# A change to a kernel

A Trainium2 kernel in raw Bass. Each change is traced through the code before it is run; then its result is given, and at the end why.

## The kernel

This version passes the check below. Parts that the changes do not touch are left out, as marked.

~~~python
from collections import deque, namedtuple
from contextlib import ExitStack
import numpy as np
import concourse.bass as bass
from concourse import mybir
F32 = mybir.dt.float32
F32R = mybir.dt.float32r
ALU = mybir.AluOpType
ACT = mybir.ActivationFunctionType
AX = mybir.AxisListType
P = 128
SEQS, TOK, DIM = 8, 128, 256
KC = DIM // P
ALL = SEQS * TOK
HALF = ALL // 2
EPS = 1e-5
HEADS, DK, SLOTS = 16, 128, 64
PAIRS = HEADS // 2
# ... lines 19 to 21 left out
QUAD = 32
C_TRI, C_TRIS, C_ID, C_COS, C_SIN, C_ONE, C_FREQ, C_BEFORE, C_LOW_W, C_LOW_U = 0, 128, 256, 384, 512, 640, 641, 645, 709, 710
C_ALL = C_LOW_U + 1
# ... lines 25 to 42 left out
FILLS = [("QK", 0), ("SN", 0), ("ST", 0), ("QK", 1), ("SN", 1), ("QK", 2), ("QK", 3), ("VG", 0), ("QK", 4),
    ("QK", 5), ("VG", 1), ("VG", 2), ("QK", 6), ("VG", 3), ("ST", 1), ("VG", 4), ("VG", 5), ("QK", 7), ("VG", 6),
    ("VG", 7), ("CS", 0), ("CS", 1)]
NFILL = len(FILLS)
NDRAIN = NFILL - 2
PLACE = {f: n for n, f in enumerate(FILLS)}
# ... lines 49 to 54 stand in the diff
        return 4 * (PAIRS - 2) + LAST_ORDER.index((i, g))
    return 4 * i + g
def at(i, g, back=0):
# ... lines 58 to 69 left out
COUNTS = {"QK": 8, "ST": 2, "SN": 2, "VG": 8, "CS": 2}
PE_ORDER = [("A", 0), ("QK", 0), ("A", 1), ("E", 0), ("SN", 0), ("ST", 0), ("A", 2), ("E", 1), ("QK", 1), ("E", 2),
    ("T", 0), ("A", 3), ("W", 0), ("SN", 1), ("QK", 2), ("T", 1), ("QK", 3), ("O", 0), ("E", 3), ("VG", 0),
# ... lines 73 to 83 stand in the diff
    ("OT", 3), ("VG", 6), ("VG", 7), ("CS", 0), ("CS", 1)]
POOL_ORDER = [("QK", 0), ("VGLO", 0), ("E", 0), ("E", 1), ("WO", 0), ("QK", 1), ("E", 2), ("QK", 2), ("SUM", 0),
    ("MS", 0), ("E", 3), ("QK", 3), ("SN", 0), ("SUM", 1), ("MS", 1), ("QK", 4), ("WOLO", 0), ("SUM", 2),
    ("SUM", 3), ("MS", 2), ("QK", 5), ("MS", 3), ("SN", 1), ("QK", 6), ("QK", 7), ("QKLO", 0)]
H_PE = [("U", 0, -1), ("TURN", 1, -1), ("QK", 0, -1), ("QK", 1, -1), ("U", 1, -1), ("VG", 0, -1), ("VG", 1, -1),
    ("VG", 2, -1), ("VG", 3, -1), ("VG", 4, -1), ("QK", 2, -1), ("SN", 0, -1), ("SN", 1, -1), ("QK", 3, -1),
    ("VG", 5, -1), ("ST", 0, -1), ("ST", 1, -1), ("VG", 6, -1), ("QK", 4, -1), ("QK", 5, -1), ("QK", 6, -1),
    ("A", 0, 0), ("QK", 7, -1), ("VG", 7, -1), ("E", 0, 0), ("CS", 0, -1), ("A", 1, 0), ("QK", 0, 0), ("SN", 0, 0),
    ("A", 2, 0), ("E", 1, 0), ("ST", 0, 0), ("T", 0, 0), ("QK", 1, 0), ("E", 2, 0), ("CS", 1, -1), ("A", 3, 0),
    ("W", 0, 0), ("SN", 1, 0), ("T", 1, 0), ("QK", 2, 0), ("E", 3, 0), ("QK", 3, 0), ("O", 0, 0), ("W", 1, 0),
    ("T", 2, 0), ("VG", 0, 0), ("QK", 4, 0), ("O", 1, 0), ("W", 2, 0), ("T", 3, 0), ("QK", 5, 0), ("OT", 0, 0),
# ... lines 95 to 118 stand in the diff
    ("SUM", 2, 0), ("MS", 0, 0), ("E", 3, 0), ("QK", 3, 0), ("MS", 1, 0), ("QK", 4, 0), ("MS", 2, 0), ("SUM", 3, 0),
    ("QK", 5, 0), ("QK", 6, 0), ("MS", 3, 0), ("SN", 0, 0), ("SN", 1, 0), ("QKLO", 0, 0), ("QK", 7, 0)]
PROJECTING = {"QK", "VG", "ST", "SN", "CS", "W2P", "VGHI", "VGLO", "QKHI", "QKLO"}
# ... lines 122 to 130 left out
    return any(step in ("6VG", "U", "GT") for step, n in names[names.index(("6CS", 0)):names.index(("6CS", 1))])
def shared_banks():
    before, last = {}, {"E": ("Y", 3, PAIRS - 3), "T": ("OT", 3, PAIRS - 3)}
    for step, n, b in X_PE_START:
        if step in LAST_TWO and LAST_TWO[step][0] in ("E", "Y", "T", "OT"):
# ... lines 136 to 141 left out
def head_plan():
    plan, last = {}, dict.fromkeys(range(8))
    for step, n, i in head_steps(H_PE):
        if step in FILLING:
            place = len(plan)
            number = place % 8 if place < SPREAD else place % 2
# ... lines 148 to 152 left out
def every_turn(engine, head, run, banks, extra=(), before=lambda step, n, i: None):
    plan = head_plan()
    for step, n, i in head_steps(head):
        before(step, n, i)
        if step in dict(extra):
# ... lines 158 to 162 left out
        run(i, attend=True)
    def last_two(step, n, i, ps=None):
        run(i, attend=True, only=[(step, n)], given=ps)
# ... lines 166 to 172 left out
class Norm:
    def __init__(self, nc, ctx, banks, xs, hn, ht_hi, ht_lo, ident, name):
        sb = lambda n, s: ctx.enter_context(nc.sbuf_tensor(f"{name}_{n}", s, F32))
        sem = lambda n: ctx.enter_context(nc.semaphore(f"{name}_{n}"))
        self.banks, self.xs, self.hn, self.ht_hi, self.ht_lo, self.ident = banks, xs, hn, ht_hi, ht_lo, ident
# ... lines 178 to 186 left out
    def vector_variance(self, dve, half):
# ... lines 188 to 191 left out
        dve.wait_ge(self.mv_done, 4 * half + 4)
        dve.tensor_scalar(self.var_eps[:, seqs, 0], self.mv[:, seqs, 1], EPS, None, ALU.add).then_inc(self.var_done, 1)
    def vector_norm(self, dve, half):
        dve.wait_ge(self.rstd_done, half + 1)
        for b in range(4 * half, 4 * half + 4):
            dve.tensor_scalar(self.hn[:, b, :], self.xs[:, b, :], self.mv[:, b, 0:1], self.rstd[:, b, 0:1],
                              ALU.subtract, ALU.mult).then_inc(self.hn_done, 1)
    def pool(self, pool):
        pool.memset(self.minus_half[:, :], -0.5).then_inc(self.half_set, 1)
        pool.wait_ge(self.half_set, 1)
        for half in range(2):
            seqs = slice(4 * half, 4 * half + 4)
            pool.wait_ge(self.var_done, half + 1)
            pool.tensor_tensor(self.rstd[:, seqs, 0], self.var_eps[:, seqs, 0], self.minus_half[:, seqs], ALU.pow).then_inc(self.rstd_done, 1)
    def tensor(self, pe, half, between=lambda half: None):
        for b in range(4):
            pe.wait_ge(self.hn_done, 4 * half + b + 1)
# ... lines 209 to 215 left out
    def scalar(self, act, half):
        for n in range(2 * half, 2 * half + 2):
            kc = n % 2
            act.wait_ge(self.turned, n + 1)
            act.activation(self.ht_hi[:, kc, half * HALF:(half + 1) * HALF], self.banks[n][:, :], ACT.Copy).then_inc(self.hi_done, 1)
    def vector_low(self, dve, half):
        for n in range(2 * half, 2 * half + 2):
            kc = n % 2
            cols = slice(half * HALF, (half + 1) * HALF)
            dve.wait_ge(self.hi_done, n + 1)
            dve.tensor_tensor(self.ht_lo[:, kc, cols], self.banks[n][:, :], self.ht_hi[:, kc, cols].bitcast(F32),
                              ALU.subtract).then_inc(self.lo_done, 1)
# ... lines 228 to 230 left out
class Rotary:
    def __init__(self, nc, ctx, con):
        sb = lambda n, s: ctx.enter_context(nc.sbuf_tensor(f"rotary_{n}", s, F32))
        sem = lambda n: ctx.enter_context(nc.semaphore(f"rotary_{n}"))
        self.con, self.pos = con, sb("pos", [P, SEQS, 2])
# ... lines 236 to 238 left out
    def vector_angles(self, dve):
# ... lines 240 to 242 left out
        for c in range(SEQS):
            dve.tensor_tensor(angle[:, 0, c, :].rearrange("p (a f) -> p a f", a=2), pos[:, c, :].unsqueeze(2).to_broadcast([P, 2, 2]),
                              freq, ALU.mult).then_inc(table, 1)
        n = SEQS
        dve.wait_ge(table, n)
        dve.tensor_scalar(angle[:, 1, :, :], angle[:, 0, :, :], np.pi / 2, None, ALU.add).then_inc(table, 1)
        dve.wait_ge(table, n + 1)
        dve.tensor_scalar(turns_[:, :, :, :], angle[:, :, :, :], 1 / TWO_PI, ROUNDER, ALU.mult, ALU.add).then_inc(table, 1)
        dve.wait_ge(table, n + 2)
        dve.tensor_scalar(turns_[:, :, :, :], turns_[:, :, :, :], ROUNDER, None, ALU.subtract).then_inc(table, 1)
        dve.wait_ge(table, n + 3)
        dve.scalar_tensor_tensor(out=angle[:, :, :, :], in0=turns_[:, :, :, :], scalar=-TWO_PI_HI, in1=angle[:, :, :, :],
                                 op0=ALU.mult, op1=ALU.add).then_inc(table, 1)
        dve.wait_ge(table, n + 4)
        dve.scalar_tensor_tensor(out=angle[:, :, :, :], in0=turns_[:, :, :, :], scalar=-(TWO_PI - TWO_PI_HI), in1=angle[:, :, :, :],
                                 op0=ALU.mult, op1=ALU.add).then_inc(table, 1)
# ... lines 259 to 263 left out
    def vector_tables(self, dve):
        cos, sin, trig = self.cos, self.sin, self.trig
        dve.wait_ge(self.trig_done, 1)
        for c in range(2):
            dve.tensor_copy(cos[:, :, :, c], trig[:, 1, :, :]).then_inc(self.tables_done, 1)
            dve.tensor_scalar(sin[:, :, :, c], trig[:, 0, :, :], 2.0 * c - 1.0, None, ALU.mult).then_inc(self.tables_done, 1)
        dve.wait_ge(self.tables_done, 4)
SlotAttention = namedtuple("SlotAttention", "sync tensor vector scalar gpsimd projections_done late_done wait_drained done_with finished places")
def slot_attention(nc, ctx, banks, xs, hn, ht_hi, ht_lo, con, rotary, early, x_in, a):
    tri, tris = con[:, C_TRI:C_TRI + TOK], con[:, C_TRIS:C_TRIS + TOK]
    ident, cos, sin = con[:, C_ID:C_ID + P], con[:, C_COS:C_COS + TOK], con[:, C_SIN:C_SIN + TOK]
    def sb(name, shape, dt=F32):
        return ctx.enter_context(nc.sbuf_tensor("sa_" + name, shape, dt))
    def sem(name):
        return ctx.enter_context(nc.semaphore("sa_" + name))
# ... lines 279 to 285 stand in the diff
    log_cs = sb("log_cs", [P, 2, HALF])
    places["late"] = nc.sbuf_base
    vg_hi, vg_lo = sb("vg_hi", [P, KC, 512], F32R), sb("vg_lo", [P, KC, 512], F32R)
    qk_hi, qk_lo = sb("qk_hi", [P, KC, 512], F32R), sb("qk_lo", [P, KC, 512], F32R)
    rope_cos, rope_sin = sb("rope_cos", [P, 2, HALF]), sb("rope_sin", [P, 2, HALF])
# ... lines 291 to 293 left out
    places["rest"] = nc.sbuf_base
    v, gate = sb("v", [P, SEQS, 2 * DK]), sb("gate", [P, SEQS, 2 * DK])
# ... lines 296 to 302 stand in the diff
    blank = junk[:, 0, :]
    wo_raw, wo = sb("wo_raw", [P, 2, DIM]), sb("wo", [P, 2, DIM])
# ... lines 305 to 308 left out
    ss, msq, rms = sb("ss", [P, 2, 4]), sb("msq", [P, 2, 4]), sb("rms", [P, 2, 4])
    minus_half, stats2, var2 = sb("minus_half", [P, 4]), sb("stats2", [P, SEQS, 6]), sb("var2", [P, SEQS])
# ... lines 311 to 319 stand in the diff
    fill, drain, summed = sem("fill"), sem("drain"), sem("summed")
    fill_apart = {n: sem("fill_" + n) for n in COUNTS}
    drain_apart = {n: sem("drain_" + n) for n in COUNTS if n != "CS"}
    def qk_split(r):
        return r + QUARTERS
    def wait_filled(engine, r, f):
        if apart(r, f):
            engine.wait_ge(fill_apart[f[0]], count_apart(r, f))
        else:
            engine.wait_ge(fill, filled(r, f))
# ... lines 330 to 348 left out
    def sync(sp):
# ... lines 350 to 358 left out
        sp.dma_start(con[:, C_COS:C_ALL], a["constants"][:, C_COS:C_ALL]).then_inc(con_in, 16)
        sp.dma_start(vg_raw[:, :, :], a["wvg"][0]).then_inc(vg_in, 16)
        sp.dma_start(ws2_raw[:, :, :], a["ws2"]).then_inc(ws2_in, 16)
        sp.dma_start(con[:, 0:C_ID], a["constants"][:, 0:C_ID]).then_inc(tri_in, 16)
# ... lines 363 to 378 left out
        sp.wait_ge(wo_scaled, PAIRS)
        sp.dma_start(wo_raw[:, :, :], a["wo"][PAIRS - 1]).then_inc(wo_in, 16)
    def tensor(pe):
# ... lines 382 to 387 left out
        def slot_inputs(half):
            pe.wait_ge(ws1_lo_done, 1)
            pe.wait_ge(norm.hi_done, 2 * half + 2)
            pe.wait_ge(norm.lo_done, 2 * half + 2)
            cols = slice(half * HALF, (half + 1) * HALF)
            for kc in range(KC):
                mm = split_product(pe, banks[4 + half][:, :], ws1_hi[:, kc, :], ws1_lo[:, kc, :],
                                   ht_hi[:, kc, cols], ht_lo[:, kc, cols], kc == 0, kc == KC - 1)
            mm.then_inc(u_ready, 1)
# ... lines 397 to 400 left out
        norm.tensor(pe, 0, between=lambda half: keep_clocked(1))
# ... lines 402 to 407 left out
        def run(i, attend, only=(), given=None):
            r = i + 1
            for step, n in only or turns(PE_ORDER, i):
# ... lines 411 to 504 left out
                elif step == "QK":
                    c, j = n // 4, n % 4
                    if not attend:
                        pe.wait_ge(norm.lo_done, 2 * c + 2)
# ... lines 509 to 512 left out
                    cols, w = slice(c * HALF, (c + 1) * HALF), slice(j * DK, (j + 1) * DK)
# ... lines 514 to 517 left out
                elif step == "VG":
                    if not attend:
                        pe.wait_ge(norm.lo_done, 2 * (n // 4) + 2)
                    if n == 0:
                        pe.wait_ge(vg_lo_done, r + 1)
                    cols = slice(n * TOK, (n + 1) * TOK)
                    for kc in range(KC):
                        mm = split_product(pe, ps[:, :], ht_hi[:, kc, cols], ht_lo[:, kc, cols],
                                           vg_hi[:, kc, :], vg_lo[:, kc, :], kc == 0, kc == KC - 1)
# ... lines 527 to 539 stand in the diff
                                       ws2_pair[:, :], start=True, stop=True)
                    mm.then_inc(filling, 1)
                elif step == "CS":
                    if not attend:
# ... lines 544 to 548 left out
        def head_waits(step, n, i):
            if step in FILLING:
                number, previous = plan[step, n, i]
# ... lines 552 to 558 stand in the diff
                wait_drained(pe, *last_fill(number))
        return every_turn(pe, H_PE, run, banks, {"TURN": lambda n: norm.tensor(pe, n), "U": slot_inputs}, before=head_waits)
    def vector(dve):
# ... lines 562 to 568 left out
        norm.vector_stats(dve, x_in, 2)
        norm.vector_norm(dve, 0)
        norm.vector_stats(dve, x_in, 3)
        norm.vector_variance(dve, 1)
        dve.wait_ge(ws1_hi_done, 1)
# ... lines 574 to 592 stand in the diff
                g, s = n, buffer_of(i, n, 2) if step in GROUPED else n % 2
                draining = drain_apart[step] if step in FILLING and apart(r, (step, n)) else drain
                if step in FILLING:
                    ps = banks[PLACE[step, n] % 2] if given is None else given
                    wait_filled(dve, r, (step, n))
                if step == "A":
# ... lines 599 to 602 left out
                    dve.tensor_tensor(att[:, s, :, :], bank(ps_a, 0, 512, 4),
                                      tris.unsqueeze(1).to_broadcast([P, 4, TOK]), ALU.mult).then_inc(masked, 1)
                elif step == "E":
# ... lines 606 to 608 left out
                    dve.tensor_tensor(okb[:, s, :, :], bank(ps_e, 0, 256, 4),
                                      enz[:, 2 * g:2 * g + 2, :].rearrange("p b (h m) -> p (b h) m", h=2), ALU.mult).then_inc(scaled, 1)
# ... lines 611 to 629 left out
                elif step == "OT":
                    dve.wait_ge(ogt_done, at(i, g))
                    dve.wait_ge(y_ready, at(i, g, 2))
                    dve.tensor_tensor(ogt_lo[:, s, :, :], bank(ps_t, 0, 512, 4), ogt_hi[:, s, :, :].bitcast(F32),
                                      ALU.subtract).then_inc(ogt_lo_done, 1)
                elif step == "Y":
                    dve.wait_ge(y_ready, at(i, g))
                    dve.wait_ge(added, at(i, g, 1))
                    dve.tensor_tensor(xs[:, 2 * g:2 * g + 2, :], bank(ps_y, 0, 512, 2), xs[:, 2 * g:2 * g + 2, :],
                                      ALU.add).then_inc(added, 1)
                elif step == "N2":
# ... lines 641 to 647 left out
                    dve.tensor_scalar(var2[:, 2 * g:2 * g + 2], early["mv"][:, 2 * g:2 * g + 2, 1], EPS, None, ALU.add).then_inc(var2_done, 1)
                elif step == "QK":
# ... lines 650 to 656 left out
                    dve.tensor_tensor(rs[0:64], psv[64:128], sin4[64:128], ALU.mult)
                    dve.tensor_tensor(rs[64:128], psv[0:64], sin4[0:64], ALU.mult).then_inc(draining, 1)
                elif step == "VG":
                    dve.wait_ge(th_done, 8 * r + n + 1)
                    if attend:
# ... lines 662 to 667 stand in the diff
                        dve.wait_ge(done, 2 * r + n - 1)
# ... lines 669 to 675 stand in the diff
        act.sem_inc(wo_hi_done, 1)
        act.preload_act_table_set("exp_and_others")
        act.wait_ge(ws1_in, 16)
        act.activation(ws1_hi[:, :, :], ws1_raw[:, :, :], ACT.Copy).then_inc(ws1_hi_done, 1)
        norm.scalar(act, 0)
        def query_weights(j):
            w = slice(j * DK, (j + 1) * DK)
            if j == 0:
                act.wait_ge(qk_in, 16)
            act.activation(qk_hi[:, :, w], qk_raw[:, :, w], ACT.Copy).then_inc(qk_hi_done, 1)
# ... lines 686 to 694 stand in the diff
        def run(i, attend, only=(), given=None):
            r = i + 1
            for step, n in only or turns(ACT_ORDER, i):
                g, s = n, buffer_of(i, n, 2) if step in GROUPED else n % 2
                if (step, n) == ("CS", 0) or (step, n) == ("CS", 1) and isinstance(r, int) and r == PAIRS - 1 and apart_sums():
                    act.preload_act_table_set("natural_log_exp_and_others")
                if step in ("VG", "CS"):
                    ps = banks[PLACE[step, n] % 2] if given is None else given
# ... lines 703 to 713 stand in the diff
                    act.activation(vg_hi[:, :, :], vg_raw[:, :, :], ACT.Copy).then_inc(vg_hi_done, 1)
                elif step == "QKHI":
                    act.wait_ge(qk_in, 16 * r + 32)
                    wait_filled(act, r, ("QK", 7))
                    act.activation(qk_hi[:, :, :], qk_raw[:, :, :], ACT.Copy).then_inc(qk_hi_done, 1)
# ... lines 719 to 726 left out
                elif step == "T":
                    act.wait_ge(t_ready, at(i, g))
                    act.wait_ge(w_ready, at(i, g, 2))
                    act.activation(qet[:, s, :, :], bank(ps_t, 0, 256, 2), ACT.Copy).then_inc(qet_done, 1)
# ... lines 731 to 738 left out
                elif step == "OT":
                    act.wait_ge(ot_ready, at(i, g))
                    act.wait_ge(y_ready, at(i, g, 2))
                    act.activation(ogt_hi[:, s, :, :], bank(ps_t, 0, 512, 4), ACT.Copy).then_inc(ogt_done, 1)
                elif step == "WOHI":
# ... lines 744 to 746 left out
                    act.activation(wo_hi[:, wo_set(i), :, :], wo[:, :, :], ACT.Copy).then_inc(wo_hi_done, 1)
                elif step == "VG":
                    if attend:
                        act.wait_ge(o_ready, at(i, n // 2))
                    act.activation(v[:, n, :], ps[:, 0:256], ACT.Copy).then_inc(v_done, 1)
# ... lines 752 to 754 left out
                elif step == "ST":
                    wait_drained(act, r, ("ST", n))
                    if attend:
                        act.wait_ge(w_ready, at(i, 2 * n + 1))
                    cols = slice(n * HALF, (n + 1) * HALF)
                    act.activation(es_t[:, cols], st[:, n, :], ACT.Exp).then_inc(es_t_done, 1)
                elif step == "SN":
# ... lines 762 to 767 left out
                    if attend:
                        wait_filled(act, i, ("CS", n))
                    act.activation(es_hi[:, n, :].rearrange("p (b m) -> p b m", b=4), es[:, 4 * n:4 * n + 4, :],
                                   ACT.Copy).then_inc(es_hi_done, 1)
                elif step == "CS":
# ... lines 773 to 779 left out
                    act.activation(enz[:, 4 * n:4 * n + 4, :], log_cs[:, n, :].rearrange("p (b m) -> p b m", b=4),
                                   ACT.Exp, scale=-1.0).then_inc(enz_done, 1)
                    if n == 1:
# ... lines 783 to 789 stand in the diff
        pool.sem_inc(wo_scaled, 1)
        pool.sem_inc(wo_lo_done, 1)
        norm.pool(pool)
        for j in range(QUARTERS):
            w = slice(j * DK, (j + 1) * DK)
            pool.wait_ge(qk_hi_done, j + 1)
            pool.tensor_tensor(qk_lo[:, :, w], qk_raw[:, :, w], qk_hi[:, :, w].bitcast(F32), ALU.subtract).then_inc(qk_lo_done, 1)
        pool.memset(minus_half[:, :], -0.5).then_inc(half_set, 1)
        pool.wait_ge(vg_hi_done, 1)
        pool.tensor_tensor(vg_lo[:, :, :], vg_raw[:, :, :], vg_hi[:, :, :].bitcast(F32), ALU.subtract).then_inc(vg_lo_done, 1)
        pool.wait_ge(gnorm_in, 16)
        pool.tensor_scalar(half_gnorm[:, :], gnorm[:, :], 0.5 * EPS ** -0.5, None, ALU.mult).then_inc(half_set, 1)
        pool.wait_ge(half_set, 2)
        def run(i, attend, only=(), given=None):
            r = i + 1
            for step, n in only or turns(POOL_ORDER, i):
                g, s = n, buffer_of(i, n, 2) if step in GROUPED else n % 2
                if step == "QK":
# ... lines 808 to 811 left out
                    pool.tensor_tensor(dst[:, h, c * HALF:(c + 1) * HALF], rope_cos[:, s, :], rope_sin[:, s, :],
                                       ALU.add).then_inc(roped, 1)
                elif step == "E":
# ... lines 815 to 817 left out
                    pool.tensor_tensor(qe[:, s, :, :], ex[:, s, :, :],
                                       enz[:, 2 * g:2 * g + 2, :].rearrange("p b (h m) -> p (b h) m", h=2), ALU.mult).then_inc(qe_done, 1)
                elif step == "SUM":
                    pool.wait_ge(exp_done, at(i, g))
                    pool.wait_ge(msq_done, at(i, g, 4))
                    pool.tensor_tensor(total2[:, buffer_of(i, g, 4), :], total[:, buffer_of(i, g, 4), :], total[:, buffer_of(i, g, 4), :], ALU.mult).then_inc(total2_done, 1)
                elif step == "MS":
# ... lines 825 to 827 left out
                    pool.tensor_tensor(msq[:, s, :], total2[:, buffer_of(i, g, 4), :], ss[:, s, :], ALU.add).then_inc(msq_done, 1)
# ... lines 829 to 831 left out
                elif step == "SN":
                    pool.wait_ge(es_hi_done, 2 * r + n + 1)
                    if attend:
                        wait_filled(pool, i, ("CS", n))
                    pool.tensor_tensor(es_lo[:, n, :].rearrange("p (b m) -> p b m", b=4), es[:, 4 * n:4 * n + 4, :],
                                       es_hi[:, n, :].bitcast(F32).rearrange("p (b m) -> p b m", b=4), ALU.subtract).then_inc(es_lo_done, 1)
                elif step == "WO":
# ... lines 839 to 841 left out
                    pool.tensor_tensor(wo[:, :, :], wo_raw[:, :, :], half_gnorm[:, 0:1].unsqueeze(2).to_broadcast([P, 2, DIM]),
                                       ALU.mult).then_inc(wo_scaled, 1)
                elif step == "WOLO":
# ... lines 845 to 847 left out
                    pool.tensor_tensor(wo_lo[:, wo_set(i), :, :], wo[:, :, :], wo_hi[:, wo_set(i), :, :].bitcast(F32), ALU.subtract).then_inc(wo_lo_done, 1)
# ... lines 849 to 852 left out
                elif step == "VGLO":
                    pool.wait_ge(vg_hi_done, r + 1)
                    pool.tensor_tensor(vg_lo[:, :, :], vg_raw[:, :, :], vg_hi[:, :, :].bitcast(F32), ALU.subtract).then_inc(vg_lo_done, 1)
                elif step == "QKLO":
                    pool.wait_ge(qk_hi_done, qk_split(r + 1))
                    pool.tensor_tensor(qk_lo[:, :, :], qk_raw[:, :, :], qk_hi[:, :, :].bitcast(F32), ALU.subtract).then_inc(qk_lo_done, 1)
        return every_turn(pool, H_POOL, run, banks)
    def projections_done(engine):
        for f in [(step, 1) for step in ("ST", "SN", "CS")] + [(step, n - 1) for step, n in LATE.items() if n]:
            wait_filled(engine, PAIRS - 1, f)
            wait_drained(engine, PAIRS - 1, f)
        engine.wait_ge(enz_done, 2 * PAIRS)
        engine.wait_ge(es_t_done, 2 * PAIRS)
        engine.wait_ge(qk_lo_done, qk_split(PAIRS - 1))
        engine.wait_ge(vg_lo_done, PAIRS)
        engine.wait_ge(roped, 8 * (PAIRS - 1) + LATE["QK"])
    def late_done(engine):
        for step in LATE:
            wait_filled(engine, PAIRS - 1, (step, 7))
            wait_drained(engine, PAIRS - 1, (step, 7))
        engine.wait_ge(roped, 8 * PAIRS)
    done_with = {0: (summed, 2 * PAIRS - 3), 1: (summed, 2 * PAIRS - 2), 2: (masked, at(PAIRS - 1, 3)), 3: (added, at(PAIRS - 1, 3)),
                 4: (ogt_lo_done, at(PAIRS - 1, 3)), 5: (w2_done, at(PAIRS - 1, 3))}
    return SlotAttention(sync, tensor, vector, scalar, gpsimd, projections_done, late_done, wait_drained, done_with, (added, at(PAIRS - 1, 3)), places)
# ... lines 877 to 906 left out
X_PE_END = [("L2", 0, 6), ("U", 1, 5), ("U", 2, 5), ("T", 0, 5), ("L2", 1, 6), ("AV", 0, 6), ("L1", 0, 7),
# ... lines 908 to 911 left out
    ("OUT", 0, 7), ("Y", 0, 6), ("T", 2, 6), ("U", 4, 6), ("Y", 1, 6), ("T", 3, 6), ("HT", 0, 7), ("Y", 2, 6),
    ("GT", 0, 7), ("U", 1, 7), ("Y", 3, 6), ("T", 4, 6), ("U", 2, 7), ("T", 0, 7), ("U", 3, 7), ("T", 1, 7),
    ("Y", 4, 6), ("U", 4, 7), ("T", 2, 7), ("Y", 0, 7), ("Y", 1, 7), ("T", 3, 7), ("Y", 2, 7), ("T", 4, 7),
    ("Y", 3, 7), ("Y", 4, 7)]
# ... lines 916 to 935 stand in the diff
    ("R", 1, 6), ("R", 2, 6), ("DV", 0, 7), ("GT", 0, 6), ("T", 4, 5), ("U", 1, 6), ("DV", 1, 7), ("U", 2, 6),
    ("T", 0, 6), ("Y", 0, 5), ("T", 1, 6), ("OUT", 0, 7), ("S3", 0, 7), ("U", 3, 6), ("HN", 0, 7), ("T", 2, 6),
    ("HT", 0, 7), ("U", 4, 6), ("T", 3, 6), ("R", 0, 7), ("R", 1, 7), ("R", 2, 7), ("GT", 0, 7), ("T", 4, 6),
# ... lines 939 to 1005 left out
    for step, n in table:
# ... lines 1007 to 1009 left out
def bank_plan():
    free, plan = deque([(0, None), (1, None)]), {}
    for turn in TURNS:
        for step, n, b in steps_of(PE_TABLES, turn):
            if (step, n) in FREED:
                free.append((FREED[step, n], None))
            if step in FILLERS:
                for part in parts_of(step, n):
                    number, before = free.popleft()
# ... lines 1019 to 1035 left out
def cross_ffn(nc, ctx, banks, xs, hn, ht_hi, ht_lo, con, rotary, early, slots, a, out):
    ident = con[:, C_ID:C_ID + P]
    def sem(name):
        return ctx.enter_context(nc.semaphore("xf_" + name))
    places = slots.places
    sb = Placed(nc, places["projections"], places["late"])
# ... lines 1042 to 1057 left out
    sb = Placed(nc, places["late"], places["scores"])
# ... lines 1059 to 1061 left out
    sb = Placed(nc, places["scores"], places["rest"])
    wt = sb("wt", [P, 8, 4, TOK])
    sb = Placed(nc, places["rest"], places["kept"])
# ... lines 1065 to 1067 left out
    avt, att = sb("avt", [P, 2, 4, TOK]), sb("att", [P, DIM])
# ... lines 1069 to 1077 left out
        sem(n) for n in ("h2_done", "top_done", "rsum_done", "att_done", "added", "g_dve")]
    stats3_done, mv3_done, var3_done, rstd3_done, hn_done = [
        sem(n) for n in ("stats3_done", "mv3_done", "var3_done", "rstd3_done", "hn_done")]
    pe_g, pe_tt, pe_l1, pe_l2, pe_av, pe_ab, pe_at, pe_out = [
        sem(n) for n in ("pe_g", "pe_tt", "pe_l1", "pe_l2", "pe_av", "pe_ab", "pe_at", "pe_out")]
    g_act, tt_done, exp_done, v_done, hi_done, avt_done, att_t_done = [
        sem(n) for n in ("g_act", "tt_done", "exp_done", "v_done", "hi_done", "avt_done", "att_t_done")]
# ... lines 1085 to 1088 left out
        sem(n) for n in ("ht_hi_done", "ht_lo_done", "gate_exp_done", "th_done", "hid_hi_done")]
    route_step, routed, gated_done, hid_done, hid_lo_done, y_added, stored = [
        sem(n) for n in ("route_step", "routed", "gated_done", "hid_done", "hid_lo_done", "y_added", "stored")]
# ... lines 1092 to 1097 left out
    def wait_bank(pe, step, n, b):
        number, before = plan[step, n, b]
# ... lines 1100 to 1103 left out
        before, m, c = before
        if before in LAST_TWO:
# ... lines 1106 to 1109 left out
        elif m in G_ACT:
# ... lines 1111 to 1150 left out
    def tensor(pe, last_two):
        for turn in TURNS:
            for step, n, b in steps_of(PE_TABLES, turn):
                p, cols = b % 3, slice(b * TOK, (b + 1) * TOK)
# ... lines 1155 to 1162 left out
                if step == "G":
                    if n == GT_KV:
# ... lines 1165 to 1167 left out
                        for part in range(2):
                            half = slice(part * DIM, (part + 1) * DIM)
# ... lines 1170 to 1276 left out
    def vector(dve, last_two):
# ... lines 1278 to 1280 left out
        for turn in TURNS:
            for step, n, b in steps_of(DVE_TABLES, turn):
                p, cols = b % 3, slice(b * TOK, (b + 1) * TOK)
# ... lines 1284 to 1394 left out
    def scalar(act, last_two):
        for turn in TURNS:
            for step, n, b in steps_of(ACT_TABLES, turn):
                p, cols = b % 3, slice(b * TOK, (b + 1) * TOK)
# ... lines 1399 to 1520 left out
def decoder_layer(nc, a, out):
    with ExitStack() as ctx:
        def sb(name, shape, dt=F32):
            return ctx.enter_context(nc.sbuf_tensor(name, shape, dt))
        banks = [ctx.enter_context(nc.psum_tensor(f"bank{n}", [P, 512], F32)) for n in range(8)]
# ... lines 1526 to 1528 left out
        con = sb("con", [P, C_ALL])
# ... lines 1530 to 1554 left out
def layouts(i):
# ... lines 1556 to 1561 left out
    ws2 = np.zeros((P, PAIRS, P), np.float32)
# ... lines 1563 to 1600 left out
~~~

## The check

Each version is built for the chip and then run in the instruction-level simulator with its race detector on. The run must end, and the outputs must be finite and agree with the reference within bounds. A version can fail by a data race, a semaphore race, a deadlock, NaN or inf, wrong values, a read of memory that it has not written, or a refusal by the build. The simulator fills memory that was never written with NaN and refuses most reads of bytes that still belong to an earlier tile. The race detector takes semaphore waits and drains, with what follows from them, as order. Queue order serves between TensorE's matmuls and transposes, except in the row-tile case below; on another engine it does not order a compute instruction's write after an earlier compute instruction's read, whatever the distance. It also counts as data races, when nothing orders them, two engines on one PSUM bank and 32-partition quadrant, reads included; two matmuls from different row tiles of one tiling mode into one bank and quadrant; and two Pool instructions in which different Q7 cores both read or both write the same 16 partitions, the cores being counted from each operand's start partition. A wait on an engine's compute instruction covers its earlier compute instructions. Most reads of SBUF or PSUM bytes last written under another tensor's name are refused, padding included.

## Change 1, to the kernel above

~~~diff
--- before.py
+++ after.py
@@ -49,6 +49,7 @@
 SPREAD = 14
 LEAD = 4
 QUARTERS = 4
+LOWER = slice(2 * QUAD, 4 * QUAD)
 LAST_ORDER = ((6, 0), (6, 1), (6, 2), (7, 0), (7, 1), (6, 3), (7, 2), (7, 3))
 def group(i, g):
     if isinstance(i, int) and i >= PAIRS - 2:
@@ -73,11 +74,11 @@
     ("W", 1), ("QK", 4), ("T", 2), ("O", 1), ("W", 2), ("T", 3), ("QK", 5), ("OT", 0), ("O", 2), ("VG", 1),
     ("VG", 2), ("QK", 6), ("W", 3), ("Y", 0), ("VG", 3), ("O", 3), ("OT", 1), ("ST", 1), ("VG", 4), ("VG", 5),
     ("Y", 1), ("OT", 2), ("QK", 7), ("VG", 6), ("OT", 3), ("Y", 2), ("VG", 7), ("CS", 0), ("Y", 3), ("CS", 1)]
-DVE_ORDER = [("A", 0), ("QK", 0), ("A", 1), ("E", 0), ("SN", 0), ("ST", 0), ("A", 2), ("E", 1), ("QK", 1),
-    ("A", 3), ("W", 0), ("SN", 1), ("E", 2), ("QK", 2), ("QK", 3), ("E", 3), ("W", 1), ("O", 0), ("VG", 0),
-    ("QK", 4), ("W", 2), ("QK", 5), ("OT", 0), ("VG", 1), ("O", 1), ("W", 3), ("VG", 2), ("QK", 6), ("Y", 0),
-    ("VG", 3), ("ST", 1), ("O", 2), ("OT", 1), ("VG", 4), ("Y", 1), ("VG", 5), ("OT", 2), ("O", 3), ("QK", 7),
-    ("VG", 6), ("OT", 3), ("Y", 2), ("VG", 7), ("Y", 3)]
+DVE_ORDER = [("W2P", 0), ("A", 0), ("QK", 0), ("A", 1), ("E", 0), ("SN", 0), ("ST", 0), ("A", 2), ("E", 1), ("QK", 1),
+    ("A", 3), ("W", 0), ("SN", 1), ("E", 2), ("QK", 2), ("QK", 3), ("E", 3), ("W", 1), ("O", 0), ("VG", 0), ("QK", 4),
+    ("W", 2), ("QK", 5), ("OT", 0), ("VG", 1), ("O", 1), ("W", 3), ("VG", 2), ("QK", 6), ("Y", 0), ("VG", 3),
+    ("ST", 1), ("O", 2), ("OT", 1), ("VG", 4), ("Y", 1), ("VG", 5), ("OT", 2), ("O", 3), ("QK", 7), ("VG", 6),
+    ("OT", 3), ("Y", 2), ("VG", 7), ("Y", 3)]
 ACT_ORDER = [("W2P", 0), ("VGHI", 0), ("E", 0), ("SN", 0), ("T", 0), ("E", 1), ("E", 2), ("T", 1), ("O", 0),
     ("VG", 0), ("E", 3), ("T", 2), ("T", 3), ("O", 1), ("ST", 0), ("OT", 0), ("WOHI", 0), ("VG", 1), ("SN", 1),
     ("VG", 2), ("O", 2), ("VG", 3), ("O", 3), ("OT", 1), ("VG", 4), ("VG", 5), ("OT", 2), ("QKHI", 0), ("ST", 1),
@@ -95,24 +96,24 @@
     ("VG", 1, 0), ("O", 2, 0), ("VG", 2, 0), ("QK", 6, 0), ("OT", 1, 0), ("W", 3, 0), ("VG", 3, 0), ("Y", 0, 0),
     ("ST", 1, 0), ("VG", 4, 0), ("O", 3, 0), ("VG", 5, 0), ("OT", 2, 0), ("Y", 1, 0), ("QK", 7, 0), ("VG", 6, 0),
     ("OT", 3, 0), ("Y", 2, 0), ("VG", 7, 0), ("CS", 0, 0), ("Y", 3, 0), ("CS", 1, 0)]
-H_DVE = [("NORM", 1, -1), ("US", 0, -1), ("LOW", 1, -1), ("QK", 0, -1), ("US", 1, -1), ("VG", 0, -1), ("W2L", 0, -1),
-    ("VG", 1, -1), ("QK", 1, -1), ("VG", 2, -1), ("VG", 3, -1), ("RA", 0, -1), ("SN", 0, -1), ("SN", 1, -1),
+H_DVE = [("NORM", 1, -1), ("US", 0, -1), ("LOW", 1, -1), ("QK", 0, -1), ("US", 1, -1), ("VG", 0, -1), ("VG", 1, -1),
+    ("QK", 1, -1), ("VG", 2, -1), ("VG", 3, -1), ("RA", 0, -1), ("W2P", 0, -1), ("SN", 0, -1), ("SN", 1, -1),
     ("VG", 4, -1), ("QK", 2, -1), ("QK", 3, -1), ("VG", 5, -1), ("VG", 6, -1), ("QK", 4, -1), ("QK", 5, -1),
-    ("QK", 6, -1), ("A", 0, 0), ("QK", 7, -1), ("ST", 0, -1), ("VG", 7, -1), ("ST", 1, -1), ("A", 1, 0), ("E", 0, 0),
-    ("QK", 0, 0), ("SN", 0, 0), ("E", 1, 0), ("A", 2, 0), ("ST", 0, 0), ("QK", 1, 0), ("A", 3, 0), ("E", 2, 0),
-    ("SN", 1, 0), ("W", 0, 0), ("QK", 2, 0), ("E", 3, 0), ("QK", 3, 0), ("W", 1, 0), ("O", 0, 0), ("VG", 0, 0),
-    ("QK", 4, 0), ("W", 2, 0), ("QK", 5, 0), ("O", 1, 0), ("VG", 1, 0), ("OT", 0, 0), ("VG", 2, 0), ("QK", 6, 0),
-    ("VG", 3, 0), ("W", 3, 0), ("ST", 1, 0), ("Y", 0, 0), ("OT", 1, 0), ("O", 2, 0), ("RT", 0, -1), ("VG", 4, 0),
-    ("OT", 2, 0), ("VG", 5, 0), ("O", 3, 0), ("Y", 1, 0), ("QK", 7, 0), ("OT", 3, 0), ("VG", 6, 0), ("Y", 2, 0),
-    ("VG", 7, 0), ("Y", 3, 0)]
-H_ACT = [("QKH", 0, -1), ("QKH", 1, -1), ("QKH", 2, -1), ("HIGH", 1, -1), ("QKH", 3, -1), ("VGH", 0, -1),
-    ("W2H", 0, -1), ("VG", 0, -1), ("VG", 1, -1), ("VG", 2, -1), ("W2P", 0, -1), ("WOHI", 0, 0), ("VG", 3, -1),
-    ("VG", 4, -1), ("TRI", 0, -1), ("VG", 5, -1), ("SN", 0, -1), ("VG", 6, -1), ("SN", 1, -1), ("RS", 0, -1),
-    ("QKHI", 0, -1), ("VG", 7, -1), ("CS", 0, -1), ("W2P", 0, 0), ("E", 0, 0), ("ST", 0, -1), ("VGHI", 0, 0),
-    ("T", 0, 0), ("SN", 0, 0), ("E", 1, 0), ("CS", 1, -1), ("E", 2, 0), ("T", 1, 0), ("O", 0, 0), ("ST", 1, -1),
-    ("E", 3, 0), ("T", 2, 0), ("VG", 0, 0), ("SN", 1, 0), ("T", 3, 0), ("O", 1, 0), ("VG", 1, 0), ("OT", 0, 0),
-    ("O", 2, 0), ("VG", 2, 0), ("OT", 1, 0), ("VG", 3, 0), ("O", 3, 0), ("VG", 4, 0), ("VG", 5, 0), ("OT", 2, 0),
-    ("ST", 0, 0), ("ST", 1, 0), ("QKHI", 0, 0), ("VG", 6, 0), ("OT", 3, 0), ("VG", 7, 0), ("CS", 0, 0), ("CS", 1, 0)]
+    ("QK", 6, -1), ("A", 0, 0), ("W2P", 0, 0), ("QK", 7, -1), ("ST", 0, -1), ("VG", 7, -1), ("ST", 1, -1),
+    ("A", 1, 0), ("E", 0, 0), ("QK", 0, 0), ("SN", 0, 0), ("E", 1, 0), ("A", 2, 0), ("ST", 0, 0), ("QK", 1, 0),
+    ("A", 3, 0), ("E", 2, 0), ("SN", 1, 0), ("W", 0, 0), ("QK", 2, 0), ("E", 3, 0), ("QK", 3, 0), ("W", 1, 0),
+    ("O", 0, 0), ("VG", 0, 0), ("QK", 4, 0), ("W", 2, 0), ("QK", 5, 0), ("O", 1, 0), ("VG", 1, 0), ("OT", 0, 0),
+    ("VG", 2, 0), ("QK", 6, 0), ("VG", 3, 0), ("W", 3, 0), ("ST", 1, 0), ("Y", 0, 0), ("OT", 1, 0), ("O", 2, 0),
+    ("RT", 0, -1), ("VG", 4, 0), ("OT", 2, 0), ("VG", 5, 0), ("O", 3, 0), ("Y", 1, 0), ("QK", 7, 0), ("OT", 3, 0),
+    ("VG", 6, 0), ("Y", 2, 0), ("VG", 7, 0), ("Y", 3, 0)]
+H_ACT = [("QKH", 0, -1), ("QKH", 1, -1), ("QKH", 2, -1), ("USH", 0, -1), ("HIGH", 1, -1), ("USH", 1, -1), ("QKH", 3, -1), ("VGH", 0, -1),
+    ("VG", 0, -1), ("VG", 1, -1), ("VG", 2, -1), ("W2P", 0, -1), ("WOHI", 0, 0), ("VG", 3, -1), ("VG", 4, -1),
+    ("TRI", 0, -1), ("VG", 5, -1), ("SN", 0, -1), ("VG", 6, -1), ("SN", 1, -1), ("RS", 0, -1), ("QKHI", 0, -1),
+    ("VG", 7, -1), ("CS", 0, -1), ("W2P", 0, 0), ("E", 0, 0), ("ST", 0, -1), ("VGHI", 0, 0), ("T", 0, 0),
+    ("SN", 0, 0), ("E", 1, 0), ("CS", 1, -1), ("E", 2, 0), ("T", 1, 0), ("O", 0, 0), ("ST", 1, -1), ("E", 3, 0),
+    ("T", 2, 0), ("VG", 0, 0), ("SN", 1, 0), ("T", 3, 0), ("O", 1, 0), ("VG", 1, 0), ("OT", 0, 0), ("O", 2, 0),
+    ("VG", 2, 0), ("OT", 1, 0), ("VG", 3, 0), ("O", 3, 0), ("VG", 4, 0), ("VG", 5, 0), ("OT", 2, 0), ("ST", 0, 0),
+    ("ST", 1, 0), ("QKHI", 0, 0), ("VG", 6, 0), ("OT", 3, 0), ("VG", 7, 0), ("CS", 0, 0), ("CS", 1, 0)]
 H_POOL = [("WO", 0, 0), ("QK", 0, -1), ("WOLO", 0, 0), ("QK", 1, -1), ("QK", 2, -1), ("SN", 0, -1), ("QK", 3, -1),
     ("SN", 1, -1), ("QK", 4, -1), ("QK", 5, -1), ("QKLO", 0, -1), ("QK", 6, -1), ("QK", 7, -1), ("E", 0, 0),
     ("SUM", 0, 0), ("E", 1, 0), ("SUM", 1, 0), ("QK", 0, 0), ("QK", 1, 0), ("E", 2, 0), ("VGLO", 0, 0), ("QK", 2, 0),
@@ -279,7 +280,8 @@
     places = {"projections": nc.sbuf_base}
     qk_raw, vg_raw = sb("qk_raw", [P, KC, 512]), sb("vg_raw", [P, KC, 512])
     ws1_raw, ws1_hi, ws1_lo = sb("ws1_raw", [P, KC, P]), sb("ws1_hi", [P, KC, P], F32R), sb("ws1_lo", [P, KC, P], F32R)
-    ws2_raw, ws2, ws2_pair = sb("ws2_raw", [P, PAIRS, P]), sb("ws2", [P, PAIRS, P], F32R), sb("ws2_pair", [P, P], F32R)
+    ws2_raw, ws2_spare, ws2_pair = sb("ws2_raw", [P, PAIRS, P]), sb("ws2", [P, PAIRS, P], F32R), sb("ws2_pair", [P, P], F32R)
+    ws2 = ws2_spare[:, 0, :]
     us = sb("us", [P, ALL], F32R)
     st, sn = sb("st", [P, 2, HALF]), sb("sn", [P, 2, HALF])
     es_hi, es_lo, tri_r = sb("es_hi", [P, 2, HALF], F32R), sb("es_lo", [P, 2, HALF], F32R), sb("tri_r", [P, TOK], F32R)
@@ -296,7 +298,6 @@
     es, es_t = sb("es", [P, SEQS, 2 * SLOTS]), sb("es_t", [P, ALL])
     enz = sb("enz", [P, SEQS, 2 * SLOTS])
     att, okb, ex = sb("att", [P, 2, 4, TOK]), sb("okb", [P, 2, 4, SLOTS]), sb("ex", [P, 2, 4, SLOTS])
-    u_full = att[:, :, :, :].rearrange("p s u t -> p (s u t)")
     qe, qet, w2t = sb("qe", [P, 2, 4, SLOTS]), sb("qet", [P, 2, 2, TOK]), sb("w2t", [P, 2, 2, 2, TOK])
     ogt_hi, ogt_lo = sb("ogt_hi", [P, 2, 4, TOK], F32R), sb("ogt_lo", [P, 2, 4, TOK], F32R)
     og, junk = sb("og", [P, 2, 4, DK]), sb("junk", [P, 4, DK])
@@ -311,9 +312,9 @@
     norm = Norm(nc, ctx, banks, xs, hn, ht_hi, ht_lo, ident, "norm1")
     con_in, ws1_in, ws2_in, gnorm_in, wo_in = sem("con_in"), sem("ws1_in"), sem("ws2_in"), sem("gnorm_in"), sem("wo_in")
     qk_in, vg_in, ident_in, tri_in, blank_set = sem("qk_in"), sem("vg_in"), sem("ident_in"), sem("tri_in"), sem("blank_set")
-    ws1_hi_done, ws1_lo_done, ws2_hi_done, ws2_done = sem("ws1_hi_done"), sem("ws1_lo_done"), sem("ws2_hi_done"), sem("ws2_done")
+    ws1_hi_done, ws1_lo_done, ws2_hi_done = sem("ws1_hi_done"), sem("ws1_lo_done"), sem("ws2_hi_done")
     qk_hi_done, qk_lo_done, vg_hi_done, vg_lo_done = sem("qk_hi_done"), sem("qk_lo_done"), sem("vg_hi_done"), sem("vg_lo_done")
-    u_ready, u_full_done, us_done = sem("u_ready"), sem("u_full_done"), sem("us_done")
+    u_ready, us_high, us_done = sem("u_ready"), sem("us_high"), sem("us_done")
     es_hi_done, es_lo_done, tri_done = sem("es_hi_done"), sem("es_lo_done"), sem("tri_done")
     wo_hi_done, wo_lo_done, ogt_lo_done = sem("wo_hi_done"), sem("wo_lo_done"), sem("ogt_lo_done")
     wo_scaled, half_set, pair_done = sem("wo_scaled"), sem("half_set"), sem("pair_done")
@@ -527,13 +528,13 @@
                     mm.then_inc(filling, 1)
                 elif step == "ST":
                     if not attend:
-                        pe.wait_ge(us_done, 4)
+                        pe.wait_ge(us_done, 2)
                     pe.wait_ge(pair_done, r + 1)
                     pe.matmul(ps[:, :], ws2_pair[:, :], us[:, n * HALF:(n + 1) * HALF],
                               start=True, stop=True).then_inc(filling, 1)
                 elif step == "SN":
                     if not attend:
-                        pe.wait_ge(us_done, 4)
+                        pe.wait_ge(us_done, 2)
                     pe.wait_ge(pair_done, r + 1)
                     for b in range(4):
                         mm = pe.matmul(ps[:, b * P:(b + 1) * P], us[:, (4 * n + b) * TOK:(4 * n + b + 1) * TOK],
@@ -552,7 +553,7 @@
                 if previous is not None:
                     wait_drained(pe, *previous)
                 elif number in (4, 5):
-                    pe.wait_ge(u_full_done, number - 3)
+                    pe.wait_ge(us_done, number - 3)
                 elif number < 4:
                     pe.wait_ge(norm.lo_done, number + 1)
             for number in ATTENDING.get((step, n), ()):
@@ -574,19 +575,11 @@
         dve.tensor_tensor(ws1_lo[:, :, :], ws1_raw[:, :, :], ws1_hi[:, :, :].bitcast(F32), ALU.subtract).then_inc(ws1_lo_done, 1)
         norm.vector_low(dve, 0)
         dve.wait_ge(con_in, 16)
-        def low_weights(n):
-            dve.wait_ge(ws2_hi_done, 1)
-            dve.scalar_tensor_tensor(out=ws2[:, :, :], in0=ws2[:, :, :].bitcast(F32), scalar=con[:, C_LOW_W:C_LOW_W + 1],
-                                     in1=ws2_raw[:, :, :], op0=ALU.mult, op1=ALU.add).then_inc(ws2_done, 1)
         def slot_inputs(half):
             cols = slice(half * HALF, (half + 1) * HALF)
             dve.wait_ge(u_ready, half + 1)
-            dve.tensor_scalar(u_full[:, cols], banks[4 + half][:, :], con[:, C_ONE:C_ONE + 1], None, ALU.add).then_inc(u_full_done, 1)
-            dve.wait_ge(u_full_done, half + 1)
-            dve.tensor_copy(us[:, cols], u_full[:, cols]).then_inc(us_done, 1)
-            dve.wait_ge(us_done, 2 * half + 1)
-            dve.scalar_tensor_tensor(out=us[:, cols], in0=us[:, cols].bitcast(F32), scalar=con[:, C_LOW_U:C_LOW_U + 1],
-                                     in1=u_full[:, cols], op0=ALU.mult, op1=ALU.add).then_inc(us_done, 1)
+            dve.wait_ge(us_high, half + 1)
+            dve.tensor_tensor(us[LOWER, cols], banks[4 + half][LOWER, :], us[LOWER, cols].bitcast(F32), ALU.subtract).then_inc(us_done, 1)
         def run(i, attend, only=(), given=None):
             r = i + 1
             for step, n in only or turns(DVE_ORDER, i):
@@ -662,6 +655,13 @@
                         dve.wait_ge(og_done, at(i, n // 2))
                     dve.scalar_tensor_tensor(out=gate[:, n, :], in0=th[:, s, :], scalar=1.0, in1=ps[:, 256:512],
                                              op0=ALU.add, op1=ALU.mult).then_inc(draining, 1)
+                elif step == "W2P":
+                    dve.wait_ge(ws2_hi_done, r + 1)
+                    if attend:
+                        wait_filled(dve, i, ("SN", 1))
+                        wait_filled(dve, i, ("ST", 1))
+                    dve.scalar_tensor_tensor(out=ws2_pair[:, :], in0=ws2.bitcast(F32), scalar=con[:, C_LOW_W:C_LOW_W + 1],
+                                             in1=ws2_raw[:, r, :], op0=ALU.mult, op1=ALU.add).then_inc(pair_done, 1)
                 elif step in ("ST", "SN"):
                     dst, done = (st, es_t_done) if step == "ST" else (sn, es_done)
                     if attend:
@@ -669,7 +669,7 @@
                     dve.tensor_scalar(dst[:, n, :], ps[:, :], -CLAMP, CLAMP, ALU.max, ALU.min).then_inc(draining, 1)
         return every_turn(dve, H_DVE, run, banks, {
             "RA": lambda n: rotary.vector_angles(dve), "RT": lambda n: rotary.vector_tables(dve), "NORM": lambda n: norm.vector_norm(dve, n),
-            "LOW": lambda n: norm.vector_low(dve, n), "US": slot_inputs, "W2L": low_weights})
+            "LOW": lambda n: norm.vector_low(dve, n), "US": slot_inputs})
     def scalar(act):
         for s in (exp_done, qet_done, squared, ogt_done):
             act.sem_inc(s, LEAD)
@@ -686,9 +686,10 @@
         def value_weights(n):
             act.wait_ge(vg_in, 16)
             act.activation(vg_hi[:, :, :], vg_raw[:, :, :], ACT.Copy).then_inc(vg_hi_done, 1)
-        def slot_weights(n):
-            act.wait_ge(ws2_in, 16)
-            act.activation(ws2[:, :, :], ws2_raw[:, :, :], ACT.Copy).then_inc(ws2_hi_done, 1)
+        def slot_inputs(half):
+            act.wait_ge(u_ready, half + 1)
+            act.activation(us[:, half * HALF:(half + 1) * HALF], banks[4 + half][:, :], ACT.Identity,
+                           bias=con[:, C_ONE:C_ONE + 1]).then_inc(us_high, 1)
         def triangle(n):
             act.wait_ge(tri_in, 16)
             act.activation(tri_r[:, :], tri, ACT.Copy).then_inc(tri_done, 1)
@@ -703,11 +704,10 @@
                     wait_filled(act, r, (step, n))
                 if step == "W2P":
                     if not attend:
-                        act.wait_ge(ws2_done, 1)
-                    if attend:
-                        wait_filled(act, i, ("SN", 1))
-                        wait_filled(act, i, ("ST", 1))
-                    act.activation(ws2_pair[:, :], ws2[:, r, :].bitcast(F32), ACT.Copy).then_inc(pair_done, 1)
+                        act.wait_ge(ws2_in, 16)
+                    else:
+                        act.wait_ge(pair_done, r)
+                    act.activation(ws2, ws2_raw[:, r, :], ACT.Copy).then_inc(ws2_hi_done, 1)
                 elif step == "VGHI":
                     act.wait_ge(vg_in, 16 * r + 16)
                     wait_filled(act, i, ("VG", 7))
@@ -783,7 +783,7 @@
                         act.preload_act_table_set("exp_and_others")
         return every_turn(act, H_ACT, run, banks, {
             "RS": lambda n: rotary.scalar(act), "HIGH": lambda n: norm.scalar(act, n), "QKH": query_weights, "VGH": value_weights,
-            "W2H": slot_weights, "TRI": triangle})
+            "TRI": triangle, "USH": slot_inputs})
     def gpsimd(pool):
         for s in (qe_done, rms_done, total2_done, msq_done):
             pool.sem_inc(s, LEAD)
@@ -916,20 +916,21 @@
 X_DVE = [("H", 0), ("G", 0), ("T", 0), ("U", 1), ("L1", 0), ("L1", 1), ("L1", 2), ("L1", 3), ("U", 2), ("DV", 0),
     ("T", 1), ("G", 3), ("DV", 1), ("L1", 4), ("L1", 5), ("L1", 6), ("L1", 7), ("U", 3), ("OUT", 0), ("S3", 0),
     ("T", 2), ("HN", 0), ("U", 4), ("HT", 0), ("T", 3), ("T", 4), ("R", 0), ("R", 1), ("GT", 0), ("R", 2), ("Y", 0)]
-X_DVE_START = [("6A", 0, 6), ("6QK", 0, 6), ("6A", 1, 6), ("6E", 0, 6), ("6ST", 0, 6), ("6QK", 1, 6), ("6QK", 2, 6),
-    ("6E", 1, 6), ("6SN", 0, 6), ("6W", 0, 6), ("6A", 2, 6), ("6QK", 3, 6), ("6QK", 4, 6), ("6E", 2, 6), ("7A", 0, 7),
-    ("6W", 1, 6), ("6O", 0, 6), ("7E", 0, 7), ("7A", 1, 7), ("6OT", 0, 6), ("6QK", 5, 6), ("7E", 1, 7), ("6W", 2, 6),
-    ("6VG", 0, 6), ("6A", 3, 6), ("6VG", 1, 6), ("6ST", 1, 6), ("6SN", 1, 6), ("6O", 1, 6), ("6Y", 0, 6),
-    ("6QK", 6, 6), ("6OT", 1, 6), ("7W", 0, 7), ("6O", 2, 6), ("6VG", 2, 6), ("6E", 3, 6), ("6OT", 2, 6),
-    ("6QK", 7, 6), ("6Y", 1, 6), ("7O", 0, 7), ("7W", 1, 7), ("7A", 2, 7), ("6Y", 2, 6), ("6W", 3, 6), ("7OT", 0, 7),
-    ("6VG", 3, 6), ("7E", 2, 7), ("7A", 3, 7), ("7Y", 0, 7), ("7N2", 0, 7), ("7E", 3, 7), ("6VG", 4, 6), ("G", 0, 0),
-    ("H", 0, 0), ("7O", 1, 7), ("FREE", 0, 0), ("6VG", 5, 6), ("7W", 2, 7), ("6O", 3, 6), ("G", 3, 0), ("6VG", 6, 6),
-    ("H", 0, 1), ("7W", 3, 7), ("7OT", 1, 7), ("7O", 2, 7), ("6VG", 7, 6), ("6OT", 3, 6), ("7Y", 1, 7), ("7N2", 1, 7),
-    ("L1", 0, 0), ("L1", 1, 0), ("L1", 2, 0), ("L1", 3, 0), ("G", 0, 1), ("7OT", 2, 7), ("6Y", 3, 6), ("L1", 4, 0),
-    ("L1", 5, 0), ("7O", 3, 7), ("L1", 6, 0), ("L1", 7, 0), ("G", 3, 1), ("H", 0, 2), ("7OT", 3, 7), ("7Y", 2, 7),
-    ("G", 0, 2), ("7Y", 3, 7), ("7N2", 2, 7), ("G", 3, 2), ("L1", 0, 1), ("L1", 1, 1), ("L1", 2, 1), ("L1", 3, 1),
-    ("DV", 0, 0), ("DV", 1, 0), ("L1", 4, 1), ("L1", 5, 1), ("L1", 6, 1), ("OUT", 0, 0), ("S3", 0, 0), ("L1", 7, 1),
-    ("HN", 0, 0), ("7N2", 3, 7), ("HT", 0, 0), ("R", 0, 0), ("GT", 0, 0), ("R", 1, 0), ("R", 2, 0)]
+X_DVE_START = [("6W2P", 0, 6), ("6A", 0, 6), ("6QK", 0, 6), ("6A", 1, 6), ("6E", 0, 6), ("6ST", 0, 6), ("6QK", 1, 6),
+    ("6QK", 2, 6), ("6E", 1, 6), ("6SN", 0, 6), ("6W", 0, 6), ("6A", 2, 6), ("6QK", 3, 6), ("6QK", 4, 6),
+    ("6E", 2, 6), ("7A", 0, 7), ("6W", 1, 6), ("6O", 0, 6), ("7E", 0, 7), ("7A", 1, 7), ("6OT", 0, 6), ("6QK", 5, 6),
+    ("7E", 1, 7), ("6W", 2, 6), ("6VG", 0, 6), ("6A", 3, 6), ("6VG", 1, 6), ("6ST", 1, 6), ("6SN", 1, 6),
+    ("6O", 1, 6), ("6Y", 0, 6), ("6QK", 6, 6), ("6OT", 1, 6), ("7W", 0, 7), ("6O", 2, 6), ("6VG", 2, 6), ("6E", 3, 6),
+    ("6OT", 2, 6), ("6QK", 7, 6), ("6Y", 1, 6), ("7O", 0, 7), ("7W", 1, 7), ("7A", 2, 7), ("6Y", 2, 6), ("6W", 3, 6),
+    ("7OT", 0, 7), ("6VG", 3, 6), ("7E", 2, 7), ("7A", 3, 7), ("7Y", 0, 7), ("7N2", 0, 7), ("7E", 3, 7),
+    ("6VG", 4, 6), ("G", 0, 0), ("H", 0, 0), ("7O", 1, 7), ("FREE", 0, 0), ("6VG", 5, 6), ("7W", 2, 7), ("6O", 3, 6),
+    ("G", 3, 0), ("6VG", 6, 6), ("H", 0, 1), ("7W", 3, 7), ("7OT", 1, 7), ("7O", 2, 7), ("6VG", 7, 6), ("6OT", 3, 6),
+    ("7Y", 1, 7), ("7N2", 1, 7), ("L1", 0, 0), ("L1", 1, 0), ("L1", 2, 0), ("L1", 3, 0), ("G", 0, 1), ("7OT", 2, 7),
+    ("6Y", 3, 6), ("L1", 4, 0), ("L1", 5, 0), ("7O", 3, 7), ("L1", 6, 0), ("L1", 7, 0), ("G", 3, 1), ("H", 0, 2),
+    ("7OT", 3, 7), ("7Y", 2, 7), ("G", 0, 2), ("7Y", 3, 7), ("7N2", 2, 7), ("G", 3, 2), ("L1", 0, 1), ("L1", 1, 1),
+    ("L1", 2, 1), ("L1", 3, 1), ("DV", 0, 0), ("DV", 1, 0), ("L1", 4, 1), ("L1", 5, 1), ("L1", 6, 1), ("OUT", 0, 0),
+    ("S3", 0, 0), ("L1", 7, 1), ("HN", 0, 0), ("7N2", 3, 7), ("HT", 0, 0), ("R", 0, 0), ("GT", 0, 0), ("R", 1, 0),
+    ("R", 2, 0)]
 X_DVE_END = [("U", 1, 5), ("T", 0, 5), ("U", 2, 5), ("L1", 0, 7), ("L1", 1, 7), ("L1", 2, 7), ("L1", 3, 7),
     ("DV", 0, 6), ("L1", 4, 7), ("L1", 5, 7), ("DV", 1, 6), ("L1", 6, 7), ("L1", 7, 7), ("U", 3, 5), ("T", 1, 5),
     ("OUT", 0, 6), ("T", 2, 5), ("S3", 0, 6), ("U", 4, 5), ("HN", 0, 6), ("T", 3, 5), ("HT", 0, 6), ("R", 0, 6),
~~~

### Trace

1. The diff, hunk by hunk.
- `LOWER = slice(64, 128)` is added.
- `DVE_ORDER`, `H_DVE` and `X_DVE_START` gain `W2P` (`6W2P`). `H_DVE` loses `W2L`.
- `H_ACT` gains `("USH", 0)` and `("USH", 1)` and loses `W2H`.
- `ws2` becomes `ws2_spare[:, 0, :]`, a [128,128] F32R view. `u_full`, an alias of `att`, is gone.
- Semaphores `ws2_done` and `u_full_done` go; `us_high` comes.
- PE `ST`/`SN` wait for `us_done` 2 (was 4). Fills into banks 4 and 5 wait for `us_done` 1 and 2.
- DVE `slot_inputs` becomes one subtract on partitions 64-127, reading bank `4 + half`.
- DVE gains the `W2P` body, writing `ws2_pair`. ACT `W2P` now writes `ws2`.
- ACT gains its own `slot_inputs`, with bias `con[:, C_ONE:C_ONE + 1]`.

2. Pair weights, first trip (i = -1, r = 0). ACT waits `ws2_in` 16, writes `ws2`, and `ws2_hi_done` becomes 1. DVE waits `ws2_hi_done` 1, writes `ws2_pair`, and `pair_done` becomes 1. PE `SN`/`ST` wait `pair_done` 1. Next trip (i = 0, r = 1): ACT waits `pair_done` 1, so the DVE read of `ws2` has finished before it is overwritten. DVE waits `ws2_hi_done` 2 plus the fills `("SN", 1)` and `("ST", 1)` of turn 0, so PE has finished reading `ws2_pair`. At r = 7, ACT waits `pair_done` 7 and DVE waits `ws2_hi_done` 8. The read of `ws2_raw[:, r, :]` on DVE is covered by ACT's wait on `ws2_in` through `ws2_hi_done`. The chain closes.

3. Could the early DVE `("W2P", 0, 0)` deadlock? It stands before `("ST", 0, -1)` and waits for PE's `("ST", 1, -1)` fill. In `H_PE` the first fourteen fills are QK0, QK1, VG0-VG4, QK2, SN0, SN1, QK3, VG5, ST0, ST1. With `SPREAD = 14`, ST0 is place 12 (bank 4) and ST1 is place 13 (bank 5). Bank 5's previous fill is place 5, VG3, which DVE drains much earlier. PE reaches ST1 without DVE draining ST0, so no cycle appears.

4. The slot-input handoff. PE writes bank 4, `u_ready` becomes 1, ACT reads bank 4 into `us[:, 0:512]`, and `us_high` becomes 1. DVE then reads `banks[4][LOWER, :]` and updates `us[LOWER, cols]`. ACT and DVE never touch the bank unordered, because of `dve.wait_ge(us_high, half + 1)`. Place 4 in bank 4 (VG2) waits `us_done` 1, and place 5 in bank 5 waits `us_done` 2, each after both readers. One input is in PSUM and one in SBUF, both starting at partition 64, and the output is SBUF F32R. That is legal for VectorE, which may take one PSUM tensor.

5. Order of `USH 1`. ACT runs `HIGH 1` first, giving `hi_done` 4; DVE `LOW 1` gives `lo_done` 4; PE `U 1` follows QK0 and QK1, whose weights come from `QKH 0` and `QKH 1`, already run. `QKH 3` stands after `USH 1`, but nothing PE needs for `U 1` depends on it by the printed lines.

6. The new operand on ACT is `con[:, C_ONE:C_ONE + 1]`, column 640. Who writes it? `sp.dma_start(con[:, C_COS:C_ALL], ...).then_inc(con_in, 16)` covers columns 384 to 710. Formerly its reader was DVE, after `dve.wait_ge(con_in, 16)`. Does ACT have that wait? Its printed program before `USH 0` is the `sem_inc` calls, the table preload, `act.wait_ge(ws1_in, 16)`, `norm.scalar(act, 0)` waiting `turned` 1 and 2, then `QKH 0..2` with `act.wait_ge(qk_in, 16)`. The line numbers show no gap there. No `con_in`.

7. Does `u_ready` 1 imply `con_in`? PE's `slot_inputs(0)` waits `ws1_lo_done` 1, `hi_done` 2 and `lo_done` 2. On DVE the order is: subtract giving `ws1_lo_done`, `norm.vector_low(dve, 0)` giving `lo_done` 1 and 2, and only then `dve.wait_ge(con_in, 16)`. All increments PE needs are issued before DVE's wait. `hi_done` comes from ACT after `turned`, and that from `hn_done` 1-4, issued by `norm.vector_norm(dve, 0)`, earlier still. The transposes use `ident`, under its own `ident_in`. Thus nothing in this chain follows `con_in`.

8. Could `qk_in` cover it through the sync queue? The Trainium skill's DMA page says completion is not FIFO per issuing engine. Here `qk_in` 16 or `ws1_in` 16 cannot stand for `con_in`: both DMAs are issued before the constants' DMA. A few PE lines (382-387, 397-400, 402-407) are left out; the printed ones show no wait on the constants, and PE before `U 0` needs only `ident`.

9. Half 1, for contrast. `USH 1` needs `u_ready` 2, hence `hi_done` 4, hence `TURN 1`, hence `hn_done` 5-8 from `("NORM", 1)`, which DVE runs after its `con_in` wait. Half 1 is ordered; only `USH 0` is exposed: a DMA write of column 640 against an ACT read.

10. Values. The old low part was `u_full - high`, with the one added in both. The new one is PSUM minus `high`, where `high` includes `C_ONE`. This agrees only if column `C_ONE` is zero on partitions 64-127. If a one stands there, the low row becomes -1 instead of 0. The `layouts` lines are left out, so this stays open. The removed `C_LOW_U` also has to mark exactly 64-127 for equality; equally unseen.

11. Other checks. Removing `u_full` from `att` only removes a dependency. ACT's `Identity` is a filler function in every table set according to the Trainium skill's ScalarE page. The `ws2` read in the new DVE `W2P` uses `C_LOW_W` after DVE's own `con_in` wait, so that constant read is covered.

12. Weighing. The missing `con_in` before ACT's first `slot_inputs` holds on every schedule for a detector that counts only waits and drains, with what follows from them. The unordered pair is the fault itself and comes before any output comparison. The `C_ONE` contents are a second, unproven risk. The forecast is a data race on `con` column 640 between the constants' DMA and ACT's `USH 0`.

Verdict before the run: it fails with a data race (chance of passing: 8 in 100).

### Result

The version failed with a data race.

~~~text
RaceCondition: Single-core race (core 0)
READ(con) without proper synchronization with prior op WRITE(con) that updates sa_con_in to 16, but this READ only waited on sa_con_in >= 0. The prior op is SDMA packets on HWDGE queue of SP (qSPDynamicHW) engines 0,1,2,3,4,5,6,7,8,9,10,11,12,13,14,15 (#7 on engine 0).
Prior Instruction I-102 :  SP DMACopy out=[dt.float32@con_set+384:[[711, 128], [1, 327]]] in=[dt.float32@in_constants_set+384:[[711, 128], [1, 327]]] queue=qSPDynamicHW mode=Copy oob_is_err=True cce_op=AluOpType.bypass single_packet=False ant_dge_precooked=True  update:S[sa_con_in]+=16
Current Instruction I-6105 : ACT Activation wait:S[sa_u_ready]>=1 out=[dt.float32r@sa_us_set:[[1024, 128], [1, 512]]] in=[dt.float32@bank4_set:[[512, 128], [1, 512]], dt.float32@con_set+640:[[711, 128], [1, 1]], 1, 0] func=ActivationFunctionType.Identity  update:S[sa_us_high]++1
~~~

## Why change 1 failed

Another version passed the same check. Against the failing version:

~~~diff
--- before.py
+++ after.py
@@ -109,7 +109,7 @@
 H_ACT = [("QKH", 0, -1), ("QKH", 1, -1), ("QKH", 2, -1), ("USH", 0, -1), ("HIGH", 1, -1), ("USH", 1, -1), ("QKH", 3, -1), ("VGH", 0, -1),
     ("VG", 0, -1), ("VG", 1, -1), ("VG", 2, -1), ("W2P", 0, -1), ("WOHI", 0, 0), ("VG", 3, -1), ("VG", 4, -1),
     ("TRI", 0, -1), ("VG", 5, -1), ("SN", 0, -1), ("VG", 6, -1), ("SN", 1, -1), ("RS", 0, -1), ("QKHI", 0, -1),
-    ("VG", 7, -1), ("CS", 0, -1), ("W2P", 0, 0), ("E", 0, 0), ("ST", 0, -1), ("VGHI", 0, 0), ("T", 0, 0),
+    ("VG", 7, -1), ("W2P", 0, 0), ("CS", 0, -1), ("E", 0, 0), ("ST", 0, -1), ("VGHI", 0, 0), ("T", 0, 0),
     ("SN", 0, 0), ("E", 1, 0), ("CS", 1, -1), ("E", 2, 0), ("T", 1, 0), ("O", 0, 0), ("ST", 1, -1), ("E", 3, 0),
     ("T", 2, 0), ("VG", 0, 0), ("SN", 1, 0), ("T", 3, 0), ("O", 1, 0), ("VG", 1, 0), ("OT", 0, 0), ("O", 2, 0),
     ("VG", 2, 0), ("OT", 1, 0), ("VG", 3, 0), ("O", 3, 0), ("VG", 4, 0), ("VG", 5, 0), ("OT", 2, 0), ("ST", 0, 0),
@@ -687,6 +687,7 @@
             act.wait_ge(vg_in, 16)
             act.activation(vg_hi[:, :, :], vg_raw[:, :, :], ACT.Copy).then_inc(vg_hi_done, 1)
         def slot_inputs(half):
+            act.wait_ge(con_in, 16)
             act.wait_ge(u_ready, half + 1)
             act.activation(us[:, half * HALF:(half + 1) * HALF], banks[4 + half][:, :], ACT.Identity,
                            bias=con[:, C_ONE:C_ONE + 1]).then_inc(us_high, 1)
~~~

The message names ACT's first `slot_inputs` (I-6105), which reads `con+640` as the bias `con[:, C_ONE:C_ONE + 1]`. The constants' DMA (I-102) writes columns 384 to 710 and raises `con_in` to 16. ACT waits only for `u_ready` 1, and the message says the read waited on `sa_con_in >= 0`.

Nothing behind `u_ready` 1 supplies the order. PE's `U 0` needs `ws1_lo_done` 1, `hi_done` 2 and `lo_done` 2. DVE issues its two of these before `dve.wait_ge(con_in, 16)`. ACT's own waits on `ws1_in` and `qk_in` do not help: both DMAs are issued before the constants' DMA, and the Trainium skill's DMA page says only a DMA's full increment shows that its data landed. The missing `con_in` wait, with the message, decides the case.

In the original kernel the reader of `C_ONE` was DVE's `slot_inputs`, which ran after DVE's own `con_in` wait. The change moved the read to ACT and left the wait behind.

The repair's `act.wait_ge(con_in, 16)`, placed before the activation, cures the fault. A chip could be harmed too: if the DMA lands late, ACT adds whatever column 640 held before. That outcome is not run.

The trace in hindsight. The forecast was right. Steps 6 and 7 decided it. Step 3 is false in "so no cycle appears": it followed only the `ST 1` fill. DVE `("W2P", 0, 0)` also waits `ws2_hi_done` 2. ACT raises that after `("CS", 0, -1)`. That fill is place 20, bank 0, whose previous fill is `QK 7`, place 18, which DVE drains after `W2P`. So a deadlock likely lay behind the race (not run; part of `head_plan` is left out). The passing version moves ACT's `("W2P", 0, 0)` before `CS 0`, which breaks the cycle. Step 10's doubt about `C_ONE` on partitions 64-127 rested on left-out lines. The passing version keeps that arithmetic and passes, so it is no fault there.

To carry over. When a computation moves to another engine, list every operand it reads and check that the new engine has a wait covering each DMA that fills one. When a step also becomes a two-engine handoff, follow both of its waits through each engine's order list for a cycle.
